# A change to a kernel

A Trainium2 kernel in Tile for eight cores. Each change is traced through the code before it is run; then its result is given, and at the end why.

## The inputs

From the reference program:

~~~python
kernel_name = 'mk_sandwich_d1_jaxref_r4_f955a5'
~~~

The reference program's inputs, by name, type and shape, before any split over the cores:

~~~text
L0_attn_x: bfloat16 [4, 1024, 256]
L0_attn_Wq: bfloat16 [256, 512]
L0_attn_bq: bfloat16 [512]
L0_attn_Wk: bfloat16 [256, 512]
L0_attn_bk: bfloat16 [512]
L0_attn_Wv: bfloat16 [256, 512]
L0_attn_bv: bfloat16 [512]
L0_attn_Wo: bfloat16 [512, 256]
L0_attn_bo: bfloat16 [256]
L0_attn_alpha: bfloat16 [8, 64]
L0_attn_aug_param: bfloat16 [1, 8, 64]
L0_attn_ln_scale: bfloat16 [256]
L0_attn_ln_bias: bfloat16 [256]
L0_ffn_slot_query: bfloat16 [1, 16, 256]
L0_ffn_d_Wq: bfloat16 [256, 256]
L0_ffn_d_Wk: bfloat16 [256, 256]
L0_ffn_d_Wv: bfloat16 [256, 256]
L0_ffn_d_Wo: bfloat16 [256, 256]
L0_ffn_d_bq: bfloat16 [256]
L0_ffn_d_bk: bfloat16 [256]
L0_ffn_d_bv: bfloat16 [256]
L0_ffn_d_bo: bfloat16 [256]
L0_ffn_c_Wq: bfloat16 [256, 256]
L0_ffn_c_Wk: bfloat16 [256, 256]
L0_ffn_c_Wv: bfloat16 [256, 256]
L0_ffn_c_Wo: bfloat16 [256, 256]
L0_ffn_c_bq: bfloat16 [256]
L0_ffn_c_bk: bfloat16 [256]
L0_ffn_c_bv: bfloat16 [256]
L0_ffn_c_bo: bfloat16 [256]
L0_ffn_e_ln_g: bfloat16 [16, 256]
L0_ffn_e_ln_b: bfloat16 [16, 256]
L0_ffn_e_W1: bfloat16 [16, 256, 1024]
L0_ffn_e_b1: bfloat16 [16, 1024]
L0_ffn_e_Wg: bfloat16 [16, 256, 1024]
L0_ffn_e_bg: bfloat16 [16, 1024]
L0_ffn_e_W2: bfloat16 [16, 1024, 256]
L0_ffn_e_b2: bfloat16 [16, 256]
~~~

## The kernel

This version passes the check below.

~~~python
from concourse import mybir
import concourse.bass as bass
from concourse.libnrt import ArmIdentity, get_dma_mask_from_physical, logical_to_physical_core_id
AF = mybir.ActivationFunctionType
ALU = mybir.AluOpType
AX = mybir.AxisListType
ET = mybir.EngineType
BF = mybir.dt.bfloat16
HF = mybir.dt.float16
F32 = mybir.dt.float32
ALL = [list(range(8))]
def input_shard_spec():
    spec = {"L0_attn_x": (("core_a", "core_b"), "hbm", None)}
    every = ("core_a", "core_b", "hbm")
    for n in ("ln_g", "ln_b", "b1", "bg", "b2"):
        spec["L0_ffn_e_" + n] = (every, None)
    for n in ("W1", "Wg", "W2"):
        spec["L0_ffn_e_" + n] = (every, None, None)
    return spec
def kernel(tc, ins, outs):
    nc = tc.nc
    with tc.sbuf_pool(name="sb", bufs=1) as sb, tc.psum_pool(name="ps", bufs=1) as pp:
        with nc.allow_low_precision(reason="half-precision matmul operands; sums stay in fp32"):
            with tc.manual_schedule(engines={ET.PE, ET.Activation, ET.DVE}):
                body(tc, ins, outs, sb, pp)
def body(tc, ins, outs, sb, pp):
    nc = tc.nc
    V, S, P, T = nc.vector, nc.scalar, nc.gpsimd, nc.tensor
    A = {k[len("L0_attn_"):]: v for k, v in ins.items() if k.startswith("L0_attn_")}
    M = {k[len("L0_ffn_"):]: v for k, v in ins.items() if k.startswith("L0_ffn_")}
    out = outs[0]
    def st(shape, dt, name):
        return sb.tile(shape, dt, name=name, tag=name)
    def pt(name, bank, dt=F32):
        return pp.tile([128, 512 if dt == F32 else 1024], dt, name=name, tag=f"bank{bank}")
    def bc(ap, axis, n):
        ap = ap.unsqueeze(axis)
        shape = list(ap.shape)
        shape[axis] = n
        return ap.broadcast_to(shape)
    fl2 = lambda ap: ap.rearrange("p a b -> p (a b)")
    fl3 = lambda ap: ap.rearrange("p a b c -> p (a b c)")
    ld = nc.sync.dma_start
    r128 = lambda a: a.rearrange("(r c) -> r c", c=128)
    kpf = lambda a: a.rearrange("(k p) f -> p k f", p=128)
    xt = st([128, 4, 256], BF, "xt")
    xsrc = A["x"][0].rearrange("(t p) d -> p t d", p=128)
    rows1 = st([18, 128], BF, "rows1")
    rowa = st([4, 128], BF, "rowa")
    wq = st([128, 2, 512], BF, "wq")
    wk = st([128, 2, 512], BF, "wk")
    wv = st([128, 2, 512], BF, "wv")
    wo = st([128, 4, 256], BF, "wo")
    for g in range(2):
        ld(out=xt[:, 2 * g:2 * g + 2, :], in_=xsrc[:, 2 * g:2 * g + 2, :])
    S.dma_start(out=wq[:], in_=kpf(A["Wq"][:, :]))
    S.preload_act_table_set("natural_log_exp_and_others")
    ld(out=rowa[:], in_=r128(A["alpha"][:, :].flatten()))
    ld(out=wk[:], in_=kpf(A["Wk"][:, :]))
    ld(out=rows1[0:4, :], in_=r128(A["bq"][:]))
    ld(out=rows1[4:8, :], in_=r128(A["bk"][:]))
    ld(out=rows1[8:12, :], in_=r128(A["bv"][:]))
    ld(out=rows1[12:16, :], in_=r128(A["aug_param"][:, :, :].flatten()))
    ld(out=rows1[16:18, :], in_=r128(A["ln_bias"][:]))
    ld(out=wo[:], in_=kpf(A["Wo"][:, :]))
    ld(out=wv[:], in_=kpf(A["Wv"][:, :]))
    gb = st([128, 256], BF, "gb")
    lnb = st([128, 256], BF, "lnb")
    bo1 = st([1, 256], BF, "bo1")
    ld(out=gb[:], in_=A["ln_scale"][:].partition_broadcast(128))
    ld(out=lnb[:], in_=A["ln_bias"][:].partition_broadcast(128))
    ld(out=bo1[:], in_=A["bo"][:].unsqueeze(0))
    sq = st([16, 256], BF, "sq")
    ld(out=sq[:], in_=M["slot_query"][0, :, :])
    W = {}
    def ldw(n):
        W[n] = st([128, 2, 256], BF, n)
        ld(out=W[n][:], in_=kpf(M[n][:, :]))
    rows2 = st([16, 128], BF, "rows2")
    for i, n in enumerate(("d_bq", "c_bq", "d_bv", "c_bv")):
        ld(out=rows2[2 * i:2 * i + 2, :], in_=r128(M[n][:]))
    for n in ("d_Wq", "d_Wk"):
        ldw(n)
    ld(out=rows2[8:12, :], in_=M["e_ln_g"][:, :].rearrange("e (r c) -> (e r) c", c=128))
    ld(out=rows2[12:16, :], in_=M["e_ln_b"][:, :].rearrange("e (r c) -> (e r) c", c=128))
    pid = nc.sync.partition_id()
    for n in ("d_Wv", "c_Wq", "c_Wo"):
        ldw(n)
    eb1 = st([1, 2, 2, 8, 128], BF, "eb1")
    ld(out=eb1[:, 0], in_=M["e_b1"][:, :].rearrange("e (f c) -> e f c", c=128).unsqueeze(0))
    ld(out=eb1[:, 1], in_=M["e_bg"][:, :].rearrange("e (f c) -> e f c", c=128).unsqueeze(0))
    def sel(t, pattern, op, base, cm):
        P.affine_select(out=t, in_=t, pattern=pattern, compare_op=op, fill=0.0, base=base, channel_multiplier=cm)
    zer = st([128, 512], HF, "zer")
    V.memset(zer[:], 0.0)
    ident = st([128, 128], HF, "ident")
    P.memset(ident[:], 1.0)
    sel(ident[:], [[-1, 128]], ALU.is_equal, 0, 1)
    eps5 = st([128, 1], F32, "eps5")
    P.memset(eps5[:], 1e-5)
    eps6 = st([128, 1], F32, "eps6")
    P.memset(eps6[:], 1e-6)
    identb = st([128, 128], BF, "identb")
    P.tensor_copy(out=identb[:], in_=ident[:])
    hm2 = st([128, 2], HF, "hm2")
    P.memset(hm2[:], 1.0)
    sel(hm2[:], [[-64, 2]], ALU.is_ge, 0, 1)
    sel(hm2[:], [[64, 2]], ALU.is_ge, 63, -1)
    ones = st([128, 128], HF, "ones")
    P.memset(ones[:], 1.0)
    hmask = st([128, 8], HF, "hmask")
    P.memset(hmask[:], 1.0)
    sel(hmask[:], [[-16, 8]], ALU.is_ge, 0, 1)
    sel(hmask[:], [[16, 8]], ALU.is_ge, 15, -1)
    ctab = st([128, 64], F32, "ctab")
    P.memset(ctab[:], 0.0)
    P.memset(ctab[:, 1:56:18], 1.0)
    ppid = nc.gpsimd.partition_id()
    cmask = st([128, 8], F32, "cmask")
    P.tensor_copy(out=cmask[:], in_=ctab[:, bass.ds(ppid * 8, 8)])
    ti = st([128, 512], F32, "ti")
    P.iota(ti[:], pattern=[[1, 512]], base=1, channel_multiplier=0, allow_small_or_imprecise_dtypes=True)
    hz = st([128, 2, 8, 4], HF, "hz")
    vt = st([128, 4, 2, 128], HF, "vt")
    selS = st([128, 16], HF, "selS")
    selSf = st([128, 16], F32, "selSf")
    iv = ident[0:16, 0:16].rearrange("p (b h q) -> p h b q", h=2, q=2)
    combo = st([16, 2, 4, 2, 2], HF, "combo")
    ndf = st([16, 4, 2, 2], F32, "ndf")
    hmaskf = st([128, 8], F32, "hmaskf")
    hmx = st([128, 8, 16], HF, "hmx")
    selq = st([3, 8, 2], HF, "selq")
    hx = st([16, 16, 16], HF, "hx")
    def dummies(n, bank, width=512):
        warm = pt("warm", bank)
        for _ in range(n):
            T.matmul(warm[:, 0:width], lhsT=zer[:, 0:128], rhs=zer[:, 0:width], start=True, stop=True)
    mv = st([128, 4, 2], F32, "mv")
    rs = st([128, 4], F32, "rs")
    b6 = [st([128, 6], F32, f"b6{t}") for t in range(4)]
    xn = st([128, 4, 256], HF, "xn")
    xT = st([128, 2, 512], HF, "xT")
    cpa = pt("cpa", 6, BF)
    cps = pt("cps", 4, BF)
    xpv = [pt(f"xps{g}", 5 + 2 * g, HF)[:, 0:512].rearrange("p (k f) -> p k f", k=2) for g in range(2)]
    cv = st([128, 16], F32, "cv")
    bq, bk, bv, au = (cv[:, 4 * i:4 * i + 4] for i in range(4))
    def rstd(dst, var, eps, scale=1.0):
        S.activation(out=dst, in_=var, func=AF.Ln, bias=eps[0:dst.shape[0]], scale=scale)
        S.activation(out=dst, in_=dst, func=AF.Exp, scale=-0.5)
    def xnorm(t):
        V.tensor_scalar(out=xn[:, t, :], in0=xt[:, t, :], scalar1=mv[:, t, 0:1], scalar2=rs[:, t:t + 1], op0=ALU.subtract, op1=ALU.mult)
    def xtrans(t):
        for k in range(2):
            T.transpose(xpv[t // 2][:, k, (t % 2) * 128:(t % 2) * 128 + 128], xn[:, t, k * 128:(k + 1) * 128], ident[:])
    nal = st([128, 4], F32, "nal")
    lnd = st([128, 4], F32, "lnd")
    dec = st([128, 4], F32, "dec")
    od2 = st([128, 4], F32, "od2")
    bvs = st([128, 4], F32, "bvs")
    hau = st([128, 4], F32, "hau")
    nld = st([128, 4], F32, "nld")
    dummies(8, 0)
    T.transpose(cpa[:, 0:4], rowa[:], identb[0:4, 0:4])
    dummies(2, 0)
    for t in (0, 1):
        V.bn_stats(out=b6[t][:], in_=xt[:, t, :])
    for t in (0, 1):
        V.bn_aggr(out=mv[:, t, :], in_=b6[t][:])
    rstd(rs[:, 0:2], mv[:, 0:2, 1], eps5)
    for t in (2, 3):
        V.bn_stats(out=b6[t][:], in_=xt[:, t, :])
    V.tensor_scalar(out=nal[:], in0=cpa[:, 0:4], scalar1=-1.0, scalar2=80.0, op0=ALU.mult, op1=ALU.min)
    for t in (2, 3):
        V.bn_aggr(out=mv[:, t, :], in_=b6[t][:])
    rstd(rs[:, 2:4], mv[:, 2:4, 1], eps5)
    S.activation(out=nal[:], in_=nal[:], func=AF.Exp)
    S.activation(out=lnd[:], in_=nal[:], func=AF.Ln, bias=1.0)
    P.tensor_scalar(out=nld[:], in0=lnd[:], scalar1=-1.0, scalar2=None, op0=ALU.mult)
    S.preload_act_table_set("exp_and_others")
    S.activation(out=dec[:], in_=lnd[:], func=AF.Exp, scale=-1.0)
    for t in (0, 1):
        xnorm(t)
        xtrans(t)
    dummies(2, 0, 256)
    for t in (2, 3):
        xnorm(t)
        xtrans(t)
    T.transpose(cps[:, 0:18], rows1[:], identb[0:18, 0:18])
    dummies(1, 0, 256)
    for g in range(2):
        V.tensor_copy(out=xT[:, :, g * 256:(g + 1) * 256], in_=xpv[g])
    V.tensor_copy(out=cv[:], in_=cps[:, 0:16])
    lbT = st([128, 2], HF, "lbT")
    V.tensor_copy(out=lbT[:], in_=cps[:, 16:18])
    P.tensor_scalar(out=hau[:], in0=au, scalar1=0.5, scalar2=None, op0=ALU.mult)
    P.tensor_scalar(out=od2[:], in0=dec[:], scalar1=-2.0, scalar2=2.0, op0=ALU.mult, op1=ALU.add)
    P.tensor_tensor(out=bvs[:], in0=od2[:], in1=bv, op=ALU.mult)
    wom = st([128, 4], F32, "wom")
    jh = st([128, 256], HF, "jh")
    junk = st([128, 512], F32, "junk")
    wop = st([128, 4, 258], HF, "wop")
    boc = st([1, 258], HF, "boc")
    gl = st([128, 256], HF, "gl")
    colf = st([128, 4], F32, "colf")
    lnbc = st([128, 256], HF, "lnbc")
    cz = st([128, 1], F32, "cz")
    vx1 = st([128, 4], F32, "vx1")
    s5 = st([128, 4], F32, "s5")
    rsi = st([128, 4], F32, "rsi")
    b6l = st([128, 6], F32, "b6l")
    lmv = st([128, 2], F32, "lmv")
    jh2 = st([128, 256], HF, "jh2")
    bom = st([1, 1], F32, "bom")
    lnm = st([128, 1], F32, "lnm")
    jhx = [jh, st([128, 256], HF, "jhb")]
    for c in range(4):
        V.tensor_scalar(out=jhx[c % 2][:], in0=wo[:, c, :], scalar1=-1.0 / 512, scalar2=None, op0=ALU.mult, op1=ALU.add, accum_out=wom[:, c:c + 1])
        P.tensor_scalar(out=wop[:, c, 0:256], in0=wo[:, c, :], scalar1=0.5, scalar2=wom[:, c:c + 1], op0=ALU.mult, op1=ALU.add)
    def pcenter(dst, src, m):
        V.tensor_scalar(out=jh[0:m.shape[0], :], in0=src, scalar1=-1.0 / 256, scalar2=None, op0=ALU.mult, op1=ALU.add, accum_out=m)
        P.tensor_scalar(out=dst, in0=src, scalar1=1.0, scalar2=m, op0=ALU.mult, op1=ALU.add)
    P.tensor_scalar(out=vx1[:], in0=mv[:, :, 1], scalar1=1.0, scalar2=1.0 + 1e-5, op0=ALU.mult, op1=ALU.add)
    colb = st([1, 1], F32, "colb")
    qs = st([128, 4, 512], HF, "qs")
    th = st([128, 4, 512], HF, "th")
    qk = st([128, 4, 512], HF, "qk")
    va = st([128, 4, 512], HF, "va")
    pwr = st([128, 4, 512], HF, "pwr")
    qpw = st([128, 4, 512], HF, "qpw")
    def power(c):
        S.activation(out=pwr[:, c, :], in_=ti[:], func=AF.Exp, scale=nld[:, c:c + 1])
    sc = pt("sc", 4)
    scv = sc[:, 0:32].rearrange("p (t h) -> p t h", h=8)
    def proj(w, c, name, bank):
        ps = pt(name, bank)
        for k in range(2):
            T.matmul(ps[:], lhsT=w[:, k, c * 128:(c + 1) * 128], rhs=xT[:, k, :], start=k == 0, stop=k == 1)
        return ps
    def scores(c):
        for t in range(4):
            T.matmul(scv[:, t, 2 * c:2 * c + 2], lhsT=qk[:, c, t * 128:(t + 1) * 128], rhs=hm2[:], start=True, stop=True)
    vps = {}
    def vevac(c):
        S.activation(out=va[:, c, :], in_=vps[c][:], func=AF.Identity, bias=bvs[:, c:c + 1], scale=od2[:, c:c + 1])
    def qkm(c):
        V.scalar_tensor_tensor(out=qk[:, c, :], in0=kps[c][:], scalar=bk[:, c:c + 1], in1=qs[:, c, :], op0=ALU.add, op1=ALU.mult)
    def qsv(c):
        S.activation(out=qs[:, c, :], in_=qps[c][:], func=AF.Identity, bias=bq[:, c:c + 1], scale=1.0)
    V.tensor_scalar(out=jh[:], in0=lnb[:], scalar1=-1.0 / 256, scalar2=None, op0=ALU.mult, op1=ALU.add, accum_out=lnm[:])
    P.tensor_scalar(out=lnbc[:], in0=lnb[:], scalar1=1.0, scalar2=lnm[:], op0=ALU.mult, op1=ALU.add)
    P.tensor_tensor(out=gl[:], in0=lnbc[:], in1=gb[:], op=ALU.mult)
    gw = st([128, 5, 256], HF, "gw")
    for i in range(4):
        gwl = P.tensor_tensor(out=gw[:, i, :], in0=wop[:, i, 0:256], in1=gl[:], op=ALU.mult)
    power(0)
    qps, kps = [], []
    for c in range(4):
        qps.append(proj(wq, c, f"q{c}", 2 * (c % 2)))
        kps.append(proj(wk, c, f"k{c}", 2 * (c % 2) + 1))
        if c >= 2:
            scores(c - 2)
        qsv(c)
        qkm(c)
    def wacc(i):
        n = 128 if i < 4 else 1
        V.tensor_scalar(out=jhx[i % 2][0:n, :], in0=gw[0:n, i, :], scalar1=1.0 / 128, scalar2=None, op0=ALU.mult, op1=ALU.add, accum_out=(colf[:, i:i + 1] if i < 4 else colb[:]))
    tanh = lambda c: S.activation(out=th[:, c, :], in_=qs[:, c, :], func=AF.Tanh, scale=hau[:, c:c + 1])
    smx = st([128, 4], F32, "smx")
    sme = st([128, 4, 8], F32, "sme")
    sms = st([128, 4], F32, "sms")
    attn = st([128, 4, 8], HF, "attn")
    u = st([128, 4, 512], HF, "u")
    asb = st([128, 4, 512], HF, "asb")
    stt = st([128, 4, 512], HF, "stt")
    prod = st([128, 4, 512], HF, "prod")
    carry = st([128, 4], F32, "carry")
    crow = [st([128, 8, 2], F32, f"crow{g}") for g in range(2)]
    crx = [st([128, 8, 2], F32, f"crx{g}") for g in range(2)]
    aps = {}
    def abro(c, bank):
        aps[c] = pt(f"a{c}", bank)
        for t in range(4):
            for j in range(2):
                T.matmul(aps[c][j * 64:j * 64 + 64, t * 128:(t + 1) * 128], lhsT=attn[:, t, 2 * c + j:2 * c + j + 1].broadcast_to([128, 64]),
                         rhs=ident[:], start=True, stop=True)
    def acopy(c):
        S.copy(out=asb[:, c, :], in_=aps[c][:])
    def center(dst, src, parts, name):
        s = st([parts, 1], F32, name + "cs")
        S.activation(out=junk[0:parts, 0:256], in_=src, func=AF.Identity, scale=-1.0 / 256, accum_out=s[:])
        S.activation(out=dst, in_=src, func=AF.Identity, bias=s[:])
    def umul(c):
        if c == 0:
            return V.tensor_tensor(out=u[:, c, :], in0=va[:, c, :], in1=aps[c][:], op=ALU.mult)
        return P.tensor_tensor(out=u[:, c, :], in0=va[:, c, :], in1=asb[:, c, :], op=ALU.mult)
    def scan(c):
        V.tensor_tensor_scan(out=stt[:, c, :], data0=dec[:, c:c + 1].broadcast_to([128, 512]), data1=u[:, c, :],
                             initial=0.0, op0=ALU.mult, op1=ALU.add)
    def gate(c, E):
        return E.tensor_tensor(out=prod[:, c, :], in0=stt[:, c, :], in1=qs[:, c, :], op=ALU.mult)
    def qpower(c):
        V.tensor_tensor(out=qpw[:, c, :], in0=qs[:, c, :], in1=pwr[:, c, :], op=ALU.mult)
    def state(g):
        V.tensor_tensor(out=crow[g][:], in0=bc(stt[:, 2 * g:2 * g + 2, 511], 1, 8), in1=bc(cmask[:], 2, 2), op=ALU.mult)
        with tc.collective(replica_groups=ALL, shared_outs=[crx[g][:]], sems=1, stream=f"s1{g}") as cc:
            inc = cc.remote_dma_broadcast_einops(crx[g][:], crow[g][:], remote_sem=cc.sems[0], rearrange="R p S f -> S p R f")
            cc.wait_inc(cc.sems[0], inc, acquire=[crx[g][:]])
    wopc = st([128, 4, 258], HF, "wopc")
    def carried(g):
        V.tensor_reduce(out=carry[:, 2 * g:2 * g + 2], in_=crx[g][:].rearrange("p r c -> p c r"), axis=AX.X, op=ALU.add)
        for c in (2 * g, 2 * g + 1):
            V.tensor_scalar(out=wopc[:, c, 0:257], in0=wop[:, c, 0:257], scalar1=carry[:, c:c + 1], scalar2=None, op0=ALU.mult)
    wps = []
    def wtile(g):
        wps.append(pt(f"w{g}", (1, 2, 0, 3)[g]))
    def wmm(lhs, rhs, first=False, last=False):
        for t in range(4):
            T.matmul(wps[t][:, 0:257], lhsT=lhs[:, t * 128:(t + 1) * 128], rhs=rhs[:, 0:257], start=first, stop=last)
    vps[0] = proj(wv, 0, "v0", 5)
    scores(2)
    tanh(0)
    vevac(0)
    dummies(1, 7)
    scores(3)
    vps[1] = proj(wv, 1, "v1", 6)
    V.tensor_scalar(out=jhx[1][0:1, :], in0=bo1[:], scalar1=-1.0 / 256, scalar2=None, op0=ALU.mult, op1=ALU.add, accum_out=bom[:])
    V.tensor_reduce(out=smx[:], in_=scv, axis=AX.X, op=ALU.max)
    V.tensor_tensor(out=sme[:], in0=scv, in1=bc(smx[:], 2, 8), op=ALU.subtract)
    S.activation(out=sme[:], in_=sme[:], func=AF.Exp, scale=0.125)
    V.bn_stats(out=b6l[:], in_=lnb[:])
    V.tensor_reduce(out=sms[:], in_=sme[:], axis=AX.X, op=ALU.add)
    V.reciprocal(out=sms[:], in_=sms[:])
    V.tensor_tensor(out=attn[:], in0=sme[:], in1=bc(sms[:], 2, 8), op=ALU.mult)
    dummies(2, 7)
    abro(0, 0)
    abro(1, 2)
    vps[2] = proj(wv, 2, "v2", 7)
    abro(2, 3)
    vps[3] = proj(wv, 3, "v3", 1)
    abro(3, 4)
    vevac(1)
    for c in range(1, 4):
        acopy(c)
        if c < 3:
            vevac(c + 1)
    wacc(0)
    wacc(1)
    umul(0)
    V.bn_aggr(out=lmv[:], in_=b6l[:])
    scan(0)
    with tc.issue_after(gwl.ins):
        umul(1)
        umul(2)
        u3 = umul(3)
    wacc(2)
    wacc(3)
    V.tensor_copy(out=wop[:, :, 256], in_=colf[:])
    scan(1)
    state(0)
    with tc.issue_after(u3.ins):
        P.tensor_scalar(out=boc[:, 0:256], in0=bo1[:], scalar1=1.0, scalar2=bom[:], op0=ALU.mult, op1=ALU.add)
        P.tensor_tensor(out=gw[0:1, 4, :], in0=boc[:, 0:256], in1=gl[0:1, :], op=ALU.mult)
        P.tensor_scalar(out=cz[:], in0=lmv[:, 1:2], scalar1=1.0, scalar2=1e-5, op0=ALU.mult, op1=ALU.add)
    scan(2)
    scan(3)
    state(1)
    with tc.issue_after(u3.ins):
        gate(0, P)
        g1last = gate(1, P)
    for c in range(1, 4):
        power(c)
    for c in range(1, 4):
        tanh(c)
    wacc(4)
    V.tensor_copy(out=boc[:, 256:257], in_=colb[:])
    carried(0)
    qpower(0)
    qpower(1)
    gate(2, V)
    gate(3, V)
    qpower(2)
    qpower(3)
    carried(1)
    worow = st([1, 258], HF, "worow")
    rps = pt("rps", 7)
    dummies(10, 5)
    for c in range(4):
        T.matmul(rps[0:1, 0:257], lhsT=ones[:, 0:1], rhs=wop[:, c, 0:257], start=c == 0, stop=False)
    for t in range(4):
        wtile(t)
    wmm(th[:, 0], wop[:, 0], first=True)
    dummies(4, 5)
    wmm(th[:, 1], wop[:, 1])
    dummies(2, 5)
    wmm(th[:, 2], wop[:, 2])
    T.matmul(rps[0:1, 0:257], lhsT=ones[0:1, 0:1], rhs=boc[:, 0:257], start=False, stop=True)
    S.copy(out=worow[:, 0:257], in_=rps[0:1, 0:257])
    S.preload_act_table_set("natural_log_exp_and_others")
    wmm(th[:, 3], wop[:, 3])
    for t in range(4):
        T.matmul(wps[t][:, 0:257], lhsT=ones[0:1, :], rhs=worow[:, 0:257], start=False, stop=False)
    for c in range(2):
        wmm(qpw[:, c], wopc[:, c])
    for c in (0, 2, 3, 1):
        wmm(prod[:, c], wop[:, c])
    wmm(qpw[:, 2], wopc[:, 2])
    wmm(qpw[:, 3], wopc[:, 3], last=True)
    c2p = pt("c2p", 6, BF)
    T.transpose(c2p[:, 0:16], rows2[:], identb[0:16, 0:16])
    for k in range(2):
        T.transpose(c2p[:, 16 + k * 16:32 + k * 16], sq[:, k * 128:(k + 1) * 128], identb[0:16, 0:16])
    wkv = c2p[:, 64:576].rearrange("p (c d) -> p c d", d=256)
    for c in range(2):
        for k in range(2):
            T.transpose(wkv[:, c, k * 128:(k + 1) * 128], W["d_Wk"][:, k, c * 128:(c + 1) * 128], identb[:])
    cv2 = st([128, 16], F32, "cv2")
    dbq, cbq, dbv, cbv = (cv2[:, 2 * i:2 * i + 2] for i in range(4))
    egc, ebc = cv2[:, 8:12], cv2[:, 12:16]
    sqT = st([128, 2, 16], HF, "sqT")
    wkT = st([128, 2, 256], HF, "wkT")
    cbvb = st([128, 2], HF, "cbvb")
    dbq4 = st([128, 4], F32, "dbq4")
    qd = pt("qd", 5)
    for t in range(4):
        for k in range(2):
            T.matmul(qd[:, 32 + t:33 + t], lhsT=xT[:, k, t * 128:(t + 1) * 128], rhs=lbT[:, k:k + 1], start=k == 0, stop=k == 1)
    qdT = st([128, 2, 16], HF, "qdT")
    qdb = st([128, 2, 8, 16], HF, "qdb")
    G = st([128, 2, 256], HF, "G")
    cboc = st([1, 256], HF, "cboc")
    up = pt("up", 7)
    upv = up[:, 0:128].rearrange("p (g e f b) -> p g e f b", g=2, e=2, f=8)
    for g in range(2):
        for e in range(2):
            for f in range(8):
                T.matmul(upv[:, g, e, f, :], lhsT=eb1[:, g, e, f, :], rhs=ones[0:1, 0:4], start=g == e == f == 0, stop=False)
    sq3 = st([3, 256], BF, "sq3")
    cbo = st([1, 256], BF, "cbo")
    b2 = st([2, 256], BF, "b2")
    w1 = st([128, 2, 2, 1024], BF, "w1")
    wg = st([128, 2, 2, 1024], BF, "wg")
    w2 = st([128, 2, 8, 256], BF, "w2")
    with tc.issue_after(g1last.ins):
        for e in range(2):
            for w in (w1, wg, w2):
                P.tensor_copy(out=w[0:8, e, 0, 0:1], in_=crx[1][0:8, 0, 0:1])
    ld(out=sq3[0:2, :], in_=M["slot_query"][0, bass.ds(pid * 2, 2), :])
    ld(out=sq3[2:3, :], in_=M["d_bo"][:].unsqueeze(0))
    ld(out=cbo[:], in_=M["c_bo"][:].unsqueeze(0))
    ld(out=b2[:], in_=M["e_b2"][:, :])
    ld(out=w1[:, 0], in_=kpf(M["e_W1"][0, :, :]))
    for n in ("d_Wo", "c_Wk", "c_Wv"):
        ldw(n)
    ld(out=wg[:, 0], in_=kpf(M["e_Wg"][0, :, :]))
    ld(out=w1[:, 1], in_=kpf(M["e_W1"][1, :, :]))
    ld(out=wg[:, 1], in_=kpf(M["e_Wg"][1, :, :]))
    for e in range(2):
        ld(out=w2[:, e], in_=kpf(M["e_W2"][e, :, :]))
    x1 = st([128, 4, 256], F32, "x1")
    am = st([128, 4, 256], HF, "am")
    ez = st([128, 4, 256], HF, "ez")
    dgs = st([128, 4, 2, 128], HF, "dgs")
    v2 = st([128, 4], F32, "v2")
    r2 = st([128, 4], F32, "r2")
    r2s = st([128, 4], F32, "r2s")
    s4 = st([128, 4], F32, "s4")
    t1 = st([128, 4], F32, "t1")
    t2 = st([128, 4], F32, "t2")
    r4 = st([128, 4], F32, "r4")
    co = st([128, 4, 4], F32, "co")
    co4 = st([128, 4, 4], F32, "co4")
    b7 = [st([128, 6], F32, f"b7{t}") for t in range(4)]
    m7 = st([128, 4, 2], F32, "m7")
    xT2 = st([128, 2, 512], HF, "xT2")
    jact = [st([128, 256], F32, f"jact{i}") for i in range(2)]
    jq = st([128, 4, 256], HF, "jq")
    p_, rz, nmu, sd = (co[:, :, j] for j in range(4))
    def ssq(src, acc, t, bias=0.0):
        S.activation(out=jact[t % 2][:], in_=src, func=AF.Square, bias=bias, accum_out=acc[:, t:t + 1])
    def bst(src, t):
        V.bn_stats(out=b7[t][:], in_=src)
        V.bn_aggr(out=m7[:, t, :], in_=b7[t][:])
    wpv = lambda t: wps[t][:, 0:256]
    ga, gb2 = slice(0, 2), slice(2, 4)
    zt = st([128, 512], HF, "zt")
    P.memset(zt[:], 0.0)
    V.reciprocal(out=rsi[:], in_=rs[:])
    V.tensor_copy(out=sd, in_=rsi[:])
    def gated(n, bank, width=512):
        V.memset(zt[:, 0:1], 0.0)
        warm = pt("warm", bank)
        for _ in range(n):
            T.matmul(warm[:, 0:width], lhsT=zt[:, 0:128], rhs=zt[:, 0:width], start=True, stop=True)
    def amul(t):
        V.tensor_tensor(out=am[:, t, :], in0=wpv(t), in1=gb[:], op=ALU.mult)
        return P.tensor_tensor(out=jq[:, t, :], in0=xn[:, t, :], in1=am[:, t, :], op=ALU.mult)
    lnx = st([128, 4], F32, "lnx")
    rz2 = st([128, 4], F32, "rz2")
    def ln_exp(dst, src, bias, scale=1.0, both=None):
        S.activation(out=lnx[:], in_=src, func=AF.Ln, bias=bias, scale=scale)
        S.activation(out=dst, in_=lnx[:], func=AF.Exp, scale=-0.5)
        if both is not None:
            S.activation(out=both[:], in_=lnx[:], func=AF.Exp, scale=-1.0)
    TT = lambda o, i0, i1, op: V.tensor_tensor(out=o, in0=i0, in1=i1, op=op)
    for t in range(4):
        amul(t)
        ssq(wpv(t), v2, t)
    ln_exp(r2[:], v2[:], eps6[:], 1.0 / 256)
    zv = lambda t: V.scalar_tensor_tensor(out=t1[:, t:t + 1], in0=m7[:, t, 1:2], scalar=r2[:, t:t + 1], in1=wps[t][:, 256:257], op0=ALU.mult, op1=ALU.add)
    for t in range(4):
        bst(am[:, t, :], t)
        if t == 2:
            zv(0)
            zv(1)
    zv(2)
    zv(3)
    S.copy(out=cv2[:], in_=c2p[:, 0:16])
    S.copy(out=sqT[:], in_=c2p[:, 16:48].rearrange("p (k s) -> p k s", s=16))
    S.activation(out=dbq4[:], in_=c2p[:, 0:4], func=AF.Identity, scale=0.25)
    S.copy(out=cbvb[:], in_=c2p[:, 6:8])
    for c in range(2):
        for k in range(2):
            T.matmul(qd[:, c * 16:(c + 1) * 16], lhsT=W["d_Wq"][:, k, c * 128:(c + 1) * 128], rhs=sqT[:, k, :], start=k == 0, stop=k == 1)
    for c in range(2):
        S.activation(out=qdT[:, c, :], in_=qd[:, c * 16:(c + 1) * 16], func=AF.Identity, bias=dbq4[:, c:c + 1], scale=0.25)
    late = P.tensor_tensor(out=qdb[:], in0=bc(qdT[:], 2, 8), in1=bc(bc(hmask[:], 2, 16), 1, 2), op=ALU.mult)
    TT(t1[:], t1[:], r2[:], ALU.mult)
    dummies(6, 4)
    for t in range(2):
        S.activation(out=jact[t][:], in_=jq[:, t, :], func=AF.Identity, scale=1.0 / 128, accum_out=s4[:, t:t + 1])
    ln_exp(rz, t1[:], cz[:], both=rz2)
    S.copy(out=wkT[:], in_=wkv)
    V.scalar_tensor_tensor(out=s5[:], in0=qd[:, 32:36], scalar=1.0 / 128, in1=rsi[:], op0=ALU.mult, op1=ALU.mult)
    TT(r2s[:], r2[:], rsi[:], ALU.mult)
    for t in range(2, 4):
        V.tensor_scalar(out=jhx[t % 2][:], in0=jq[:, t, :], scalar1=1.0 / 128, scalar2=None, op0=ALU.mult, op1=ALU.add, accum_out=s4[:, t:t + 1])
    TT(t2[:], s4[:], r2s[:], ALU.mult)
    TT(t2[:], t2[:], s5[:], ALU.add)
    TT(t2[:], t2[:], rz, ALU.mult)
    V.scalar_tensor_tensor(out=rz2[:], in0=rz2[:], scalar=-1e-5, in1=vx1[:], op0=ALU.mult, op1=ALU.add)
    TT(t2[:], t2[:], rz2[:], ALU.add)
    ln_exp(r4[:], t2[:], 0.0)
    TT(p_, rz, r2[:], ALU.mult)
    V.scalar_tensor_tensor(out=nmu, in0=p_, scalar=-1.0, in1=m7[:, :, 0], op0=ALU.mult, op1=ALU.mult)
    gps = pt("gps", 4)
    gv = gps[:].rearrange("p (k c h) -> p k c h", k=2, c=2)
    for k in range(2):
        for c in range(2):
            T.matmul(gv[:, k, c, :], lhsT=wkT[:, c, k * 128:(k + 1) * 128], rhs=qdb[:, c].rearrange("p h s -> p (h s)"), start=True, stop=True)
    gated(2, 5)
    S.copy(out=G[:], in_=gps[:].rearrange("p (k f) -> p k f", k=2))
    with tc.issue_after(late.ins):
        P.tensor_copy(out=hmaskf[:], in_=hmask[:])
        P.tensor_copy(out=hmx[:], in_=bc(hmask[:], 2, 16))
        P.memset(selq[:], 1.0)
        sel(selq[0:2], [[0, 8], [-1, 2]], ALU.is_equal, 0, 1)
        P.memset(hx[:], 1.0)
        sel(hx[:], [[-1, 16], [0, 16]], ALU.is_equal, 0, 1)
    V.tensor_reduce(out=selSf[:], in_=ident[:].rearrange("p (h s) -> p s h", s=16), axis=AX.X, op=ALU.add)
    V.tensor_copy(out=selS[:], in_=selSf[:])
    TT(co4[:], co[:], bc(r4[:], 2, 4), ALU.mult)
    for t in range(4):
        for i, j in enumerate((0, 3)):
            V.tensor_scalar(out=dgs[:, t, i, :], in0=ident[:], scalar1=co4[:, t, j:j + 1], scalar2=None, op0=ALU.mult)
        if t in (0, 1):
            S.activation(out=ez[:, t, :], in_=lnbc[:], func=AF.Identity, bias=co4[:, t, 2:3], scale=co4[:, t, 1:2])
        else:
            late2 = P.tensor_scalar(out=ez[:, t, :], in0=lnbc[:], scalar1=co4[:, t, 1:2], scalar2=co4[:, t, 2:3], op0=ALU.mult, op1=ALU.add)
    for g in range(2):
        x2v = [pt(f"x2p{g}{k}", 2 * g + k) for k in range(2)]
        for i in range(2):
            t = 2 * g + i
            for k in range(2):
                f = slice(k * 128, (k + 1) * 128)
                o = x2v[k][:, i * 128:(i + 1) * 128]
                T.matmul(o, lhsT=am[:, t, f], rhs=dgs[:, t, 0, :], start=True, stop=False)
                T.matmul(o, lhsT=xn[:, t, f], rhs=dgs[:, t, 1, :], start=False, stop=False)
                T.matmul(o, lhsT=ez[:, t, f], rhs=ident[:], start=False, stop=True)
        for k in range(2):
            (V.tensor_copy if k == 0 else S.copy)(out=xT2[:, k, g * 256:(g + 1) * 256], in_=x2v[k][:, 0:256])
    with tc.issue_after(late2.ins):
        for t in range(4):
            P.tensor_scalar(out=x1[:, t, :], in0=lnbc[:], scalar1=rz[:, t:t + 1], scalar2=nmu[:, t:t + 1], op0=ALU.mult, op1=ALU.add)
            P.tensor_tensor(out=x1[:, t, :], in0=x1[:, t, :], in1=xt[:, t, :], op=ALU.add)
    sT = [pt(f"sT{c}", 3 + c) for c in range(2)]
    nm = st([128, 2], F32, "nm")
    ls = st([128, 2], F32, "ls")
    PT = st([128, 2, 512], HF, "PT")
    Pm = st([128, 2, 512], HF, "Pm")
    rl = st([128, 2], F32, "rl")
    lse = st([128, 2], F32, "lse")
    lm = st([128, 2, 8], F32, "lm")
    om = st([128, 2, 8, 16], HF, "om")
    selr = st([128, 2, 16], HF, "selr")
    for c in range(2):
        for k in range(2):
            T.matmul(sT[c][:], lhsT=G[:, k, c * 128:(c + 1) * 128], rhs=xT2[:, k, :], start=k == 0, stop=k == 1)
        V.tensor_reduce(out=nm[:, c:c + 1], in_=sT[c][:], axis=AX.X, op=ALU.max, negate=True)
        S.activation(out=PT[:, c, :], in_=sT[c][:], func=AF.Exp, bias=nm[:, c:c + 1], accum_out=ls[:, c:c + 1])
    for g in range(2):
        vp = pt(f"dv{g}", 5 + g)
        for i in range(2):
            ts = slice((2 * g + i) * 128, (2 * g + i + 1) * 128)
            for k in range(2):
                T.matmul(vp[:, i * 256:(i + 1) * 256], lhsT=xT2[:, k, ts], rhs=W["d_Wv"][:, k, :], start=k == 0, stop=k == 1)
        (V.tensor_copy if g == 0 else S.copy)(out=vt[:, 2 * g:2 * g + 2], in_=vp[:].rearrange("p (t c f) -> p t c f", t=2, c=2))
    S.activation(out=lse[:], in_=ls[:], func=AF.Ln)
    center(cboc[:], cbo[:], 1, "cboc")
    op = pt("op", 3)
    sxp = pt("sxp", 4)
    sxl = pt("sxl", 2)
    opv = op[:, 0:256].rearrange("p (c f) -> p c f", c=2)
    ptp = [pt(f"ptp{c}", c, HF) for c in range(2)]
    for c in range(2):
        for t in range(4):
            T.transpose(ptp[c][:, t * 128:(t + 1) * 128], PT[:, c, t * 128:(t + 1) * 128], ident[:])
        V.tensor_copy(out=Pm[:, c, :], in_=ptp[c][:, 0:512])
        if c == 0:
            V.reciprocal(out=rl[:], in_=ls[:])
    for c in range(2):
        V.tensor_scalar(out=selr[:, c, :], in0=selS[:], scalar1=rl[:, c:c + 1], scalar2=64.0, op0=ALU.mult, op1=ALU.mult)
        for t in range(4):
            T.matmul(opv[:, c, :], lhsT=Pm[:, c, t * 128:(t + 1) * 128], rhs=vt[:, t, c, :], start=t == 0, stop=t == 3)
    V.tensor_tensor(out=lse[:], in0=lse[:], in1=nm[:], op=ALU.subtract)
    V.tensor_tensor(out=lm[:], in0=bc(hmaskf[:], 1, 2), in1=bc(lse[:], 2, 8), op=ALU.mult)
    T.matmul(sxl[0:16, 0:16], lhsT=selSf[:], rhs=fl2(lm[:]), start=True, stop=True)
    V.scalar_tensor_tensor(out=om[:].rearrange("p c h d -> p c (h d)"), in0=opv, scalar=1.0 / 64,
                           in1=bc(hmx[:].rearrange("p h d -> p (h d)"), 1, 2), op0=ALU.mult, op1=ALU.mult)
    for c in range(2):
        T.matmul(sxp[0:16, c * 128:(c + 1) * 128], lhsT=selr[:, c, :], rhs=om[:, c].rearrange("p h d -> p (h d)"), start=True, stop=True)
    sx = st([16, 144], F32, "sx")
    rx = st([16, 144], F32, "rx")
    V.tensor_copy(out=sx[:, 128:144], in_=sxl[0:16, 0:16])
    S.copy(out=sx[:, 0:128].bitcast(HF), in_=sxp[0:16, 0:256])
    with tc.collective(replica_groups=ALL, shared_outs=[rx[:]], sems=1, stream="s2") as cc:
        inc = cc.remote_dma_broadcast_einops(rx[:], sx[:], remote_sem=cc.sems[0], rearrange="R (S q) f -> S (R q) f")
        cc.wait_inc(cc.sems[0], inc, acquire=[rx[:]])
    rxb = rx[:, 0:128].bitcast(HF)
    for h in range(2):
        V.tensor_copy(out=combo[:, 0, :, h], in_=iv[:, 0])
        V.tensor_tensor(out=combo[:, 1, :, h], in0=iv[:, 1], in1=iv[:, 0], op=ALU.subtract)
        V.tensor_tensor(out=ndf[:, :, h], in0=iv[:, 0], in1=iv[:, 1], op=ALU.subtract)
    cbq4 = dbq4[:, 2:4]
    cq = st([128, 2, 512], HF, "cq")
    for c in range(2):
        qp = pt(f"cq{c}", 5 + c)
        for k in range(2):
            T.matmul(qp[:], lhsT=W["c_Wq"][:, k, c * 128:(c + 1) * 128], rhs=xT2[:, k, :], start=k == 0, stop=k == 1)
        S.activation(out=cq[:, c, :], in_=qp[:], func=AF.Identity, bias=cbq4[:, c:c + 1], scale=0.25)
    cwm = st([128, 2], F32, "cwm")
    cwo = st([128, 2, 256], HF, "cwo")
    for c in range(2):
        V.tensor_scalar(out=jh[:], in0=W["c_Wo"][:, c, :], scalar1=-1.0 / 256, scalar2=None, op0=ALU.mult, op1=ALU.add, accum_out=cwm[:, c:c + 1])
    for c in range(2):
        V.tensor_scalar(out=cwo[:, c, :], in0=W["c_Wo"][:, c, :], scalar1=cwm[:, c:c + 1], scalar2=None, op0=ALU.add)
    dummies(2, 3, 512)
    gpid = nc.partition_id()
    ep = pt("ep", 0)
    epo = ep[:, 0:64].rearrange("p (c s) -> p c s", c=2)
    ewx = ep[:, 64:96].rearrange("p (c s) -> p c s", c=2)
    ew = ep[0:16, 128:144]
    T.matmul(ew, lhsT=rx[:, 128:144], rhs=ndf[:].rearrange("p b h q -> p (b h q)"), start=True, stop=True)
    for c in range(2):
        T.matmul(epo[:, c, :], lhsT=rxb[:, c * 128:(c + 1) * 128], rhs=combo[:].rearrange("p a b h q -> p (a b h q)"), start=True, stop=True)
    wsm = st([16, 16], F32, "wsm")
    wsh = st([16, 16], HF, "wsh")
    eo0 = st([128, 2, 16], F32, "eo0")
    eod = st([128, 2, 16], F32, "eod")
    S.activation(out=wsm[:], in_=ew, func=AF.Exp)
    V.tensor_scalar(out=wsm[:], in0=wsm[:], scalar1=1.0, scalar2=None, op0=ALU.add)
    V.reciprocal(out=wsh[:], in_=wsm[:])
    for c in range(2):
        S.activation(out=eo0[:, c, :], in_=epo[:, c, 0:16], func=AF.Identity, bias=dbv[:, c:c + 1], scale=1.0)
    V.tensor_copy(out=eod[:], in_=epo[:, :, 16:32])
    for c in range(2):
        T.matmul(ewx[:, c, :], lhsT=hx[:, c * 8:(c + 1) * 8, :].rearrange("p h d -> p (h d)"), rhs=wsh[:], start=True, stop=True)
    eo = st([128, 2, 16], HF, "eo")
    V.tensor_tensor(out=eod[:], in0=ewx, in1=eod[:], op=ALU.mult)
    V.tensor_tensor(out=eo[:], in0=eod[:], in1=eo0[:], op=ALU.add)
    eop = pt("eop", 1)
    yp = pt("yp", 2)
    sq16 = fl2(selq[:])
    T.matmul(eop[0:16, 0:256], lhsT=sq16, rhs=sq3[:], start=True, stop=False)
    for c in range(2):
        T.matmul(eop[0:16, 0:256], lhsT=eo[:, c, :], rhs=W["d_Wo"][:, c, :], start=False, stop=c == 1)
    ypT = yp[:, 0:32].rearrange("p (k n) -> p k n", k=2)
    for k in range(2):
        f = slice(k * 128, (k + 1) * 128)
        T.matmul(ypT[:, k, :], lhsT=sq3[:, f], rhs=sq16, start=k == 0, stop=False)
        T.matmul(ypT[:, k, :], lhsT=b2[:, f], rhs=selq[0:2].rearrange("p a q -> p (a q)"), start=False, stop=False)
        for c in range(2):
            T.matmul(ypT[:, k, :], lhsT=W["d_Wo"][:, c, f], rhs=eo[:, c, :], start=False, stop=False)
    crp = pt("crp", 4)
    for c in range(2):
        T.matmul(crp[0:1, 0:256], lhsT=cbvb[:, c:c + 1], rhs=cwo[:, c, :], start=c == 0, stop=False)
    T.matmul(crp[0:1, 0:256], lhsT=ones[0:1, 0:1], rhs=cboc[:], start=False, stop=True)
    crow2 = st([1, 256], HF, "crow2")
    e6 = st([16, 6], F32, "e6")
    emv = st([16, 2], F32, "emv")
    ers = st([16, 1], F32, "ers")
    hb = st([16, 256], HF, "hb")
    V.bn_stats(out=e6[:], in_=eop[0:16, 0:256])
    V.bn_aggr(out=emv[:], in_=e6[:])
    rstd(ers[:], emv[:, 1:2], eps5)
    S.activation(out=crow2[:], in_=crp[0:1, 0:256], func=AF.Identity, scale=1.0 / 16)
    S.preload_act_table_set("exp_and_others")
    V.tensor_scalar(out=hb[:], in0=eop[0:16, 0:256], scalar1=emv[:, 0:1], scalar2=ers[:], op0=ALU.subtract, op1=ALU.mult)
    htp = pt("htp", 3, HF)
    for k in range(2):
        T.transpose(htp[:, k * 16:(k + 1) * 16], hb[:, k * 128:(k + 1) * 128], ident[0:16, 0:16])
    hT = st([128, 2, 2, 4], HF, "hT")
    hv = htp[:, 0:32].rearrange("p (k b h q) -> p k b h q", k=2, b=4, h=2)
    hg = st([128, 2, 2, 4], F32, "hg")
    col = lambda m: bc(m.rearrange("p (q k) -> p k q", k=2), 3, 4)
    V.tensor_tensor(out=hg[:], in0=hv[:, :, :, 0, :].rearrange("p k b q -> p k q b"), in1=col(egc), op=ALU.mult)
    V.tensor_tensor(out=hT[:], in0=hg[:], in1=col(ebc), op=ALU.add)
    for e in range(2):
        for g, wt in enumerate((w1, wg)):
            for f in range(8):
                for k in range(2):
                    T.matmul(upv[:, g, e, f, :], lhsT=wt[:, e, k, f * 128:(f + 1) * 128], rhs=hT[:, k, e, :], start=False, stop=(e == g == k == 1 and f == 7))
    TH = st([128, 2, 64], F32, "TH")
    S.activation(out=TH[:], in_=up[:, 0:128].rearrange("p (g n) -> p g n", g=2), func=AF.Tanh, scale=0.5)
    S.preload_act_table_set("natural_log_exp_and_others")
    V.scalar_tensor_tensor(out=TH[:], in0=TH[:], scalar=1.0, in1=up[:, 0:128].rearrange("p (g n) -> p g n", g=2), op0=ALU.add, op1=ALU.mult)
    V.scalar_tensor_tensor(out=hz[:].rearrange("p e f b -> p (e f b)"), in0=TH[:, 0], scalar=0.25, in1=TH[:, 1], op0=ALU.mult, op1=ALU.mult)
    def x1sum(t):
        V.scalar_tensor_tensor(out=x1[:, t, :], in0=am[:, t, :], scalar=p_[:, t:t + 1], in1=x1[:, t, :], op0=ALU.mult, op1=ALU.add)
    for e in range(2):
        for k in range(2):
            for f in range(8):
                T.matmul(ypT[:, k, :].rearrange("p (b h q) -> p b h q", b=4, h=2)[:, :, :, e], lhsT=w2[:, e, f, k * 128:(k + 1) * 128],
                         rhs=bc(hz[:, e, f, :], 2, 2), start=False, stop=e == k == 1 and f == 7)
    dummies(3, 3)
    x1sum(0)
    og = st([128, 8, 4], HF, "og")
    org = st([128, 8, 4], HF, "org")
    V.tensor_copy(out=og[:].rearrange("p s (k q) -> p s k q", k=2), in_=ypT.rearrange("p k (s q) -> p s k q", q=2))
    for t in range(1, 4):
        x1sum(t)
    with tc.collective(replica_groups=ALL, shared_outs=[org[:]], sems=1, stream="s3") as cc:
        inc = cc.remote_dma_broadcast_einops(org[:], og[:], remote_sem=cc.sems[0], rearrange="R p S f -> S p R f")
        cc.wait_inc(cc.sems[0], inc, acquire=[org[:]])
    everyf = st([128, 8, 512], F32, "every")
    every = everyf[:].bitcast(BF)
    kv = pt("kv", 6)
    kvv = kv[:, 0:64].rearrange("p (a c s) -> p a c s", a=2, c=2)
    kvb = st([128, 2, 2, 16, 8], HF, "kvb")
    for a, wn in enumerate(("c_Wk", "c_Wv")):
        for c in range(2):
            for k in range(2):
                T.matmul(kvv[:, a, c, :].rearrange("p (r q) -> p r q", q=2), lhsT=W[wn][:, k, c * 128:(c + 1) * 128], rhs=org[:, :, 2 * k:2 * k + 2], start=k == 0, stop=k == 1)
        if a == 0:
            dummies(1, 3)
        V.tensor_tensor(out=kvb[:, a], in0=bc(kvv[:, a], 3, 8), in1=bc(bc(hmask[:], 1, 16), 1, 2), op=ALU.mult)
    K = lambda a, c: kvb[:, a, c].rearrange("p s h -> p (s h)")
    VW = st([128, 2, 256], HF, "VW")
    at = st([128, 2, 512], HF, "at")
    yo = st([128, 4, 256], BF, "yo")
    fv = st([128, 4], F32, "fv")
    fr = st([128, 4], F32, "fr")
    sps, cn, csm, sbx, abx = [], [], [], [], []
    for g in range(2):
        sps.append(pt(f"cs{g}", g))
        for i in range(2):
            t = 2 * g + i
            for c in range(2):
                T.matmul(sps[g][:, i * 256 + c * 128:i * 256 + c * 128 + 128], lhsT=cq[:, c, t * 128:(t + 1) * 128], rhs=K(0, c), start=True, stop=True)
    vwp = pt("vwp", 5)
    for c in range(2):
        T.matmul(vwp[:, c * 256:(c + 1) * 256], lhsT=K(1, c), rhs=cwo[:, c, :], start=c == 0, stop=False)
    T.matmul(vwp[:].rearrange("p (c f) -> p c f", c=2), lhsT=ones[0:1, :], rhs=bc(crow2[:], 1, 2), start=False, stop=True)
    for t in range(4):
        cn.append(st([128, 2, 8], F32, f"cn{t}"))
        csm.append(st([128, 2, 8], F32, f"csm{t}"))
        sbx.append(st([128, 2, 16, 8], HF, f"sb{t}"))
        abx.append(st([128, 2, 16, 8], HF, f"ab{t}"))
    rch = [st([128, 2, 8], HF, f"rch{t}") for t in range(4)]
    spv = lambda t: sps[t // 2][:, (t % 2) * 256:(t % 2) * 256 + 256]
    fps = {}
    def fM(t):
        V.tensor_reduce(out=cn[t][:], in_=spv(t).rearrange("p (c s h) -> p c h s", c=2, s=16), axis=AX.X, op=ALU.max)
    def fS(t):
        V.tensor_tensor(out=sbx[t][:], in0=spv(t).rearrange("p (c s h) -> p c s h", c=2, s=16), in1=bc(cn[t][:], 2, 16), op=ALU.subtract)
    def fE(t):
        S.activation(out=sbx[t][:], in_=sbx[t][:], func=AF.Exp)
    def fC1(t):
        V.tensor_reduce(out=csm[t][:], in_=sbx[t][:].rearrange("p c s h -> p c h s"), axis=AX.X, op=ALU.add)
    def fC2(t):
        V.reciprocal(out=rch[t][:], in_=csm[t][:])
    def fC3(t):
        V.tensor_tensor(out=abx[t][:], in0=sbx[t][:], in1=bc(rch[t][:], 2, 16), op=ALU.mult)
    def fT(t):
        ap = pt(f"at{t}", (3, 4, 3, 4)[t], HF)
        for c in range(2):
            T.transpose(ap[:, c * 128:c * 128 + 128], abx[t][:, c].rearrange("p s h -> p (s h)"), ident[:])
        S.copy(out=at[:, :, t * 128:(t + 1) * 128], in_=ap[:, 0:256].rearrange("p (c f) -> p c f", c=2))
    fo = lambda t: fps[t][:, 0:256]
    def vwc(_):
        S.copy(out=fl2(VW[:]), in_=vwp[:])
    def fO(t):
        fps[t] = pt(f"f{t}", (2, 7, 6, 5)[t])
        for c in range(2):
            T.matmul(fo(t), lhsT=at[:, c, t * 128:(t + 1) * 128], rhs=VW[:, c, :], start=c == 0, stop=c == 1)
    def fQ(t):
        S.activation(out=junk[:, 0:256], in_=fo(t), func=AF.Square, accum_out=fv[:, t:t + 1])
    def fR(t):
        rstd(fr[:, t:t + 1], fv[:, t:t + 1], eps5, 1.0 / 256)
    def fY(t):
        V.scalar_tensor_tensor(out=yo[:, t, :], in0=fo(t), scalar=fr[:, t:t + 1], in1=x1[:, t, :], op0=ALU.mult, op1=ALU.add)
    def own(g):
        nc.sync.dma_start(out=outv[:, 0, 2 * g:2 * g + 2, :], in_=yo[:, 2 * g:2 * g + 2, :])
    outv = out[:, :, :].rearrange("b (h t p) d -> p (b h) t d", p=128, h=2)
    def send(t):
        f = slice(t * 256, (t + 1) * 256)
        with tc.collective(replica_groups=ALL, shared_outs=[every[:, :, f]], sems=1, stream=f"s4{t}") as cc:
            for arm in tc.SwitchCoreId(n=128, engines=[ET.Pool]):
                me = arm.logical % 8
                pa = ArmIdentity(logical_to_physical_core_id(arm.logical - me), n=128).pa
                if me:
                    cc.remote_dma(every[:, me, f], yo[:, t, :], remote_sem=cc.sems[0], pid=pa.pnc, routing_id=pa.rid,
                                  dma_engine_mask=get_dma_mask_from_physical(arm.pa.phys, pa.phys))
                else:
                    cc.wait_entry_barrier(synchronizes=[every[:, :, f]])
                    n = 0
                    for r in range(1, 8):
                        src = ArmIdentity(logical_to_physical_core_id(arm.logical + r), n=128).pa
                        n += bin(get_dma_mask_from_physical(src.phys, arm.pa.phys)).count("1")
                    cc.wait_inc(cc.sems[0], n, acquire=[every[:, :, f]])
    fD = lambda n: dummies(n, 7)
    for op_ in (fM, 0), (fS, 0), (fE, 0), (vwc, 0), (fM, 1), (fC1, 0), (fC2, 0), (fS, 1), (fD, 2), (fC3, 0), (fE, 1), (fT, 0), (fM, 2), (fC1, 1), (fS, 2), \
            (fC2, 1), (fE, 2), (fO, 0), (fC3, 1), (fQ, 0), (fT, 1), (fM, 3), (fR, 0), (fS, 3), (fC1, 2), (fE, 3), (fO, 1), (fC2, 2), \
            (fY, 0), (fC3, 2), (fQ, 1), (fT, 2), (fC1, 3), (fR, 1), (fC2, 3), (fO, 2), (fC3, 3), (fQ, 2), (fY, 1), (fT, 3), (fR, 2), (fO, 3), (fQ, 3), (fY, 2), \
            (fR, 3), (fY, 3):
        op_[0](op_[1])
    for t in range(4):
        send(t)
    with tc.If(gpid == 0):
        for t in range(4):
            nc.sync.dma_start(out=outv[:, 1:8, t, :], in_=every[:, 1:8, t * 256:(t + 1) * 256])
            if t in (0, 2):
                own(t // 2)
~~~

## The check

Each version is built for the chip and then run in the instruction-level simulator with its race detector on. The run must end, and the outputs must be finite and agree with the reference within bounds. A version can fail by a data race, a semaphore race, a deadlock, NaN or inf, wrong values, a read of memory that it has not written, or a refusal by the build. The simulator fills memory that was never written with NaN and refuses most reads of bytes that still belong to an earlier tile. Tile gives a tile its slot at its first write; tiles of one tag take their slots in the order in which the code first writes them, while other ready work may be reordered; a deadlock over slots is found when the kernel is built. The race detector takes semaphore waits and drains, with what follows from them, as order. Queue order serves between TensorE's matmuls and transposes, except in the row-tile case below; on another engine it does not order a compute instruction's write after an earlier compute instruction's read, whatever the distance. It also counts as data races, when nothing orders them, two engines on one PSUM bank and 32-partition quadrant, reads included; two matmuls from different row tiles of one tiling mode into one bank and quadrant; and two Pool instructions in which different Q7 cores both read or both write the same 16 partitions, the cores being counted from each operand's start partition. A wait on an engine's compute instruction covers its earlier compute instructions. Most reads of SBUF or PSUM bytes last written under another tensor's name are refused, padding included.

## Change 1, to the kernel above

~~~diff
--- before.py
+++ after.py
@@ -293,14 +293,14 @@
     def umul(c):
         if c == 0:
             return V.tensor_tensor(out=u[:, c, :], in0=va[:, c, :], in1=aps[c][:], op=ALU.mult)
-        return P.tensor_tensor(out=u[:, c, :], in0=va[:, c, :], in1=asb[:, c, :], op=ALU.mult)
+        return (V if c == 3 else P).tensor_tensor(out=u[:, c, :], in0=va[:, c, :], in1=asb[:, c, :], op=ALU.mult)
     def scan(c):
         V.tensor_tensor_scan(out=stt[:, c, :], data0=dec[:, c:c + 1].broadcast_to([128, 512]), data1=u[:, c, :],
                              initial=0.0, op0=ALU.mult, op1=ALU.add)
     def gate(c, E):
         return E.tensor_tensor(out=prod[:, c, :], in0=stt[:, c, :], in1=qs[:, c, :], op=ALU.mult)
-    def qpower(c):
-        V.tensor_tensor(out=qpw[:, c, :], in0=qs[:, c, :], in1=pwr[:, c, :], op=ALU.mult)
+    def qpower(c, E):
+        return E.tensor_tensor(out=qpw[:, c, :], in0=qs[:, c, :], in1=pwr[:, c, :], op=ALU.mult)
     def state(g):
         V.tensor_tensor(out=crow[g][:], in0=bc(stt[:, 2 * g:2 * g + 2, 511], 1, 8), in1=bc(cmask[:], 2, 2), op=ALU.mult)
         with tc.collective(replica_groups=ALL, shared_outs=[crx[g][:]], sems=1, stream=f"s1{g}") as cc:
@@ -328,7 +328,7 @@
     V.tensor_reduce(out=smx[:], in_=scv, axis=AX.X, op=ALU.max)
     V.tensor_tensor(out=sme[:], in0=scv, in1=bc(smx[:], 2, 8), op=ALU.subtract)
     S.activation(out=sme[:], in_=sme[:], func=AF.Exp, scale=0.125)
-    V.bn_stats(out=b6l[:], in_=lnb[:])
+    qpower(0, V)
     V.tensor_reduce(out=sms[:], in_=sme[:], axis=AX.X, op=ALU.add)
     V.reciprocal(out=sms[:], in_=sms[:])
     V.tensor_tensor(out=attn[:], in0=sme[:], in1=bc(sms[:], 2, 8), op=ALU.mult)
@@ -340,70 +340,74 @@
     vps[3] = proj(wv, 3, "v3", 1)
     abro(3, 4)
     vevac(1)
+    tanh(1)
     for c in range(1, 4):
         acopy(c)
         if c < 3:
             vevac(c + 1)
+    with tc.issue_after(gwl.ins):
+        P.tensor_scalar(out=boc[:, 0:256], in0=bo1[:], scalar1=1.0, scalar2=bom[:], op0=ALU.mult, op1=ALU.add)
+        gwl = P.tensor_tensor(out=gw[0:1, 4, :], in0=boc[:, 0:256], in1=gl[0:1, :], op=ALU.mult)
     wacc(0)
     wacc(1)
+    wacc(2)
     umul(0)
-    V.bn_aggr(out=lmv[:], in_=b6l[:])
     scan(0)
     with tc.issue_after(gwl.ins):
         umul(1)
-        umul(2)
-        u3 = umul(3)
-    wacc(2)
+        u3 = umul(2)
     wacc(3)
     V.tensor_copy(out=wop[:, :, 256], in_=colf[:])
     scan(1)
     state(0)
-    with tc.issue_after(u3.ins):
-        P.tensor_scalar(out=boc[:, 0:256], in0=bo1[:], scalar1=1.0, scalar2=bom[:], op0=ALU.mult, op1=ALU.add)
-        P.tensor_tensor(out=gw[0:1, 4, :], in0=boc[:, 0:256], in1=gl[0:1, :], op=ALU.mult)
-        P.tensor_scalar(out=cz[:], in0=lmv[:, 1:2], scalar1=1.0, scalar2=1e-5, op0=ALU.mult, op1=ALU.add)
+    wacc(4)
+    V.tensor_copy(out=boc[:, 256:257], in_=colb[:])
     scan(2)
+    umul(3)
     scan(3)
     state(1)
     with tc.issue_after(u3.ins):
         gate(0, P)
         g1last = gate(1, P)
+    with tc.issue_after(g1last.ins):
+        g1last = qpower(1, P)
+    V.bn_stats(out=b6l[:], in_=lnb[:])
+    V.bn_aggr(out=lmv[:], in_=b6l[:])
+    with tc.issue_after(g1last.ins):
+        P.tensor_scalar(out=cz[:], in0=lmv[:, 1:2], scalar1=1.0, scalar2=1e-5, op0=ALU.mult, op1=ALU.add)
+    for c in range(2, 4):
+        tanh(c)
     for c in range(1, 4):
         power(c)
-    for c in range(1, 4):
-        tanh(c)
-    wacc(4)
-    V.tensor_copy(out=boc[:, 256:257], in_=colb[:])
     carried(0)
-    qpower(0)
-    qpower(1)
+    gate(3, V)
     gate(2, V)
-    gate(3, V)
-    qpower(2)
-    qpower(3)
+    qpower(2, V)
+    qpower(3, V)
     carried(1)
     worow = st([1, 258], HF, "worow")
     rps = pt("rps", 7)
-    dummies(10, 5)
+    for t in range(4):
+        wtile(t)
+    dummies(2, 5)
+    wmm(th[:, 0], wop[:, 0], first=True)
+    wmm(th[:, 1], wop[:, 1])
     for c in range(4):
         T.matmul(rps[0:1, 0:257], lhsT=ones[:, 0:1], rhs=wop[:, c, 0:257], start=c == 0, stop=False)
-    for t in range(4):
-        wtile(t)
-    wmm(th[:, 0], wop[:, 0], first=True)
-    dummies(4, 5)
-    wmm(th[:, 1], wop[:, 1])
-    dummies(2, 5)
+    T.matmul(rps[0:1, 0:257], lhsT=ones[0:1, 0:1], rhs=boc[:, 0:257], start=False, stop=True)
     wmm(th[:, 2], wop[:, 2])
-    T.matmul(rps[0:1, 0:257], lhsT=ones[0:1, 0:1], rhs=boc[:, 0:257], start=False, stop=True)
     S.copy(out=worow[:, 0:257], in_=rps[0:1, 0:257])
     S.preload_act_table_set("natural_log_exp_and_others")
     wmm(th[:, 3], wop[:, 3])
+    dummies(1, 5)
+    wmm(prod[:, 0], wop[:, 0])
+    wmm(prod[:, 1], wop[:, 1])
     for t in range(4):
         T.matmul(wps[t][:, 0:257], lhsT=ones[0:1, :], rhs=worow[:, 0:257], start=False, stop=False)
-    for c in range(2):
-        wmm(qpw[:, c], wopc[:, c])
-    for c in (0, 2, 3, 1):
-        wmm(prod[:, c], wop[:, c])
+    wmm(qpw[:, 0], wopc[:, 0])
+    wmm(prod[:, 3], wop[:, 3])
+    wmm(prod[:, 2], wop[:, 2])
+    wmm(qpw[:, 1], wopc[:, 1])
     wmm(qpw[:, 2], wopc[:, 2])
     wmm(qpw[:, 3], wopc[:, 3], last=True)
     c2p = pt("c2p", 6, BF)
~~~

### Trace

1. The hunks in order.
 - `umul`: c == 3 moves to V. It touches `va`, `asb`, `u`.
 - `qpower` takes an engine and returns its instruction. It touches `qs`, `pwr`, `qpw`.
 - `V.bn_stats(out=b6l...)` leaves its early place, and `qpower(0, V)` stands there.
 - `tanh(1)` goes before the `acopy` loop. It touches `th[:, 1]`, `qs[:, 1]`.
 - The `boc` and `gw[0:1, 4, :]` Pool instructions move ahead of `umul(1)`, and `gwl` is rebound.
 - `wacc(2)` moves before `umul(0)`, and `wacc(4)` with the `boc` column copy before `scan(2)`. `u3` is now `umul(2)`, and `umul(3)` follows `scan(2)`.
 - `qpower(1, P)` is placed after `gate(1, P)`, and `g1last` is rebound to it. `bn_stats`, `bn_aggr` and `cz` follow.
 - `tanh(2)`, `tanh(3)` come next, then `power(1..3)`. Gates 3 and 2 swap, and `qpower(2)`, `qpower(3)` stay on V.
 - PE: `wtile` precedes the `rps` matmuls, dummies shrink, and the accumulation into banks 1, 2, 0, 3 is reordered.

2. `umul(3)` on V. It reads `va[:, 3, :]` and `asb[:, 3, :]`. Their writers are `vevac(3)`, traced in the trip c = 2 of the copy loop, and `acopy(3)` in trip c = 3. Both stand above. It writes `u[:, 3, :]`, which `scan(3)` reads on the next DVE line, and Tile supplies that semaphore. Both inputs start at partition 0, so the different-quadrant hazard of the Vector engine does not arise. ACT's `acopy(3)` waits for nothing that DVE does later, so no cycle forms.

3. `qpower(0, V)`. Is `pwr[:, 0, :]` written? `power(0)` is traced before the projection loop, and `qsv(0)` writes `qs[:, 0, :]` inside it. Both precede. Output `qpw[:, 0, :]` has no earlier reader.

4. `tanh(1)`. It reads `qs[:, 1, :]` from `qsv(1)` and `hau` from Pool, both earlier. The active set is `exp_and_others`, which the Trainium skill's ScalarE page lists with tanh and exp together. No wrong table is met.

5. The `boc` move. `P.tensor_scalar(out=boc[:, 0:256], in0=bo1[:], ..., scalar2=bom[:]` needs `bom`, written by the DVE line after `vps[1]`, above. `gw[0:1, 4, :]` needs `gl[0:1, :]`, written by Pool before. `with tc.issue_after(gwl.ins)` evaluates the old `gwl` on entry, and the rebinding inside gives the later block the new one, so the chain is gw[3], boc, gw[4], umul(1), umul(2). No edge points backwards.

6. `wacc` by hand. i = 2 reads `gw[:, 2]` and writes `colf[:, 2:3]`; i = 3 the same for 3; both precede `V.tensor_copy(out=wop[:, :, 256], in_=colf[:])`. i = 4 uses n = 1, reads `gw[0:1, 4, :]`, writes `colb`, and then `boc[:, 256:257]` is copied. DVE waits here on Pool's gw[4], which waits only on `bom` and `gl`, both from earlier DVE instructions. No deadlock.

7. `qpower(1, P)`. It runs `E.tensor_tensor(out=qpw[:, c, :], in0=qs[:, c, :], in1=pwr[:, c, :], op=ALU.mult)` with c = 1, so it reads `pwr[:, 1, :]`. The operands are all SBUF, legal on Pool. Who writes `pwr[:, 1, :]` before it? `power(c)` is called at two places: `power(0)` before the projections, and `for c in range(1, 4): power(c)`. The second is traced after `qpower(1, P)`, after `bn_stats`, `cz`, and `tanh(2)`, `tanh(3)`. Its first trip is c = 1, the very slice wanted. In the version before, that loop stood above `qpower(1)`.

8. Could scheduling save it? Dependencies follow the traced accesses: a read followed by a write gives a write-after-read edge. So the ACT instruction `power(1)` must wait for the Pool read, and Pool's freedom to reorder cannot place the read after the write. Could the bytes hold data from elsewhere? `pwr` has its own tag in a pool with bufs=1, gets its slot when `power(0)` writes it, and no earlier line writes slice 1. The 512 fp16 values per partition are therefore never written, and are NaN in the simulator. The read happens on every schedule. The edge is ordered, so it is not a race and makes no cycle.

9. Where that value goes: `wmm(qpw[:, 1], wopc[:, 1])` would add it to all four `wps` tiles, and so to every row of the output.

10. `qpower(2, V)` and `qpower(3, V)` follow the power loop in trace order, so slices 2 and 3 are written first. Only slice 1 is affected.

11. `cz`. `bn_stats` and `bn_aggr` on `lnb` precede the Pool `cz` line, and `lmv` is read only there. Its consumer `ln_exp(rz, t1[:], cz[:], ...)` is much later. The chain ends cleanly.

12. `g1last` as `qpower(1, P)`: the one-element copies into `w1`, `wg`, `w2` are queued after it, on the same engine, and they read `crx[1]` after its collective. No backward edge.

13. PE order and banks. w0 takes bank 1 (v3, last read by `vevac(3)`), w1 bank 2 (a1, `acopy(1)`), w2 bank 0 (a0, `umul(0)`), w3 bank 3 (a2, `acopy(2)`). All readers precede. `rps` in bank 7 starts at c = 0 and closes with the `boc` matmul before `S.copy` into `worow`. The first `wmm` sets start=True once per bank, and `wmm(qpw[:, 3], ...)` still closes with last=True. `wmm(prod[:, 0])` and `wmm(prod[:, 1])` need Pool's gates only, and prod 3 and 2 need DVE gates issued without waiting on PE. Every term still appears once: th 0-3, prod 0-3, worow, qpw 0-3.

14. Weighing: the moved accumulations, the V `umul(3)` and the bank handovers hold. Step 7 does not: `qpower(1, P)` consumes `pwr[:, 1, :]` ahead of its only writer on every schedule. The expected first failure is the read of never-written memory; NaN downstream is its consequence.

Verdict before the run: it reads memory that it has not written, or goes out of bounds (chance of passing: 3 in 100).

### Result

The version read memory that it had not written, or went out of bounds.

~~~text
concourse.bass_interp.WorkerFailure: Worker process crashed during simulation: 1 (exit code 1), 5 (exit code 1), 6 (exit code 1)
Worker 1 raised RuntimeError: Attempt to read data for sbuf tensor pwr_301 (id: 84) accessed memory that's uninitialized
(The other workers' errors are in this exception's `raised`, and on stderr.)
~~~

## Trying a fix

Step 7 found it: the message's `pwr_301` is the tile `pwr`, whose slice 1 `qpower(1, P)` reads before `power(1)` is traced. The repair must supply that write first. Only `power(1)` moves, so `tanh(2)` and `tanh(3)` still precede the other two powers.

~~~diff
--- before.py
+++ after.py
@@ -370,4 +370,5 @@
         gate(0, P)
         g1last = gate(1, P)
+    power(1)
     with tc.issue_after(g1last.ins):
         g1last = qpower(1, P)
@@ -378,5 +379,5 @@
     for c in range(2, 4):
         tanh(c)
-    for c in range(1, 4):
+    for c in range(2, 4):
         power(c)
     carried(0)
~~~

`power(1)` reads only `ti` and `nld`, both written early, so ACT can run it after `acopy(3)` and Pool then waits for it. Each slice of `pwr` is still written once. ACT waits for nothing later on Pool, so no cycle forms. The remaining risk is a fault in the reordered PE section or the Pool chain that the early stop hid; none shows in the code. Chance of passing: 90 in 100.

The patched version passed the check.

The run confirms that with `power(1)` traced above `qpower(1, P)` the whole version passes, so the early stop hid no second fault that this check finds; it was not run on a chip. The patch cures the fault, since the Pool read now depends on its real writer. It gives up the place of `tanh(2)` and `tanh(3)` ahead of `power(1)` in ACT's order. Right after `power(0)` would be another place to mend, untested.

## Why change 1 failed

The deciding rule, that never-written memory may as a rule not be read, comes from the check. Tile draws dependencies from the order in which accesses are traced, and so orders a read only after writes above it. Before the change, `qpower(1)` stood below the loop over `power(c)`, and that protected the slice. A chip would be harmed too (not run): Pool would multiply `qs[:, 1, :]` by whatever the bytes held.

The trace in hindsight. The forecast before the first run was right. Step 7 decided it, and step 8 showed that scheduling cannot put the write first. Step 9's spread to four `wps` tiles fits the code, though the run stopped at the read.

One detail of step 6 is false: it calls `bom` and `gl` both results of earlier DVE instructions, but `gl` is written by Pool in `P.tensor_tensor(out=gl[:], ...)`, as step 5 says. Its conclusion that there is no deadlock stands, since that Pool instruction is also earlier.

Step 4 rests on one table set for exp and tanh; the Trainium skill's "ScalarE: Activation LUTs" lists both in `exp_and_others`. The patched version bears out steps 2, 5, 6 and 13 in the simulator as to the absence of races and deadlocks, since it keeps the V `umul(3)`, the early `boc` and `gw[0:1, 4, :]`, the moved `wacc` calls and the matmul order.

To carry over. When a read is moved earlier in a Tile kernel, on whatever engine, or a write is moved later, find the writer of each slice it reads, by index, and check that this writer is traced above it; a write to another slice of the same tile does not serve.
